# A change to a kernel

A Trainium2 kernel in raw Bass. Each change is traced through the code before it is run; then its result is given, and at the end why.

## The inputs

From the reference program:

~~~python
kernel_name = 'mk_seq_postln_d1_jaxref_r4_5ff5ba'
~~~

The reference program's inputs, by name, type and shape:

~~~text
L0_attn_x: float32 [4, 1024, 512]
L0_attn_wq: float32 [512, 512]
L0_attn_bq: float32 [512]
L0_attn_wk: float32 [512, 512]
L0_attn_bk: float32 [512]
L0_attn_wv: float32 [512, 512]
L0_attn_bv: float32 [512]
L0_attn_wo: float32 [512, 512]
L0_attn_bo: float32 [512]
L0_ffn_gate_w: float32 [8, 512]
L0_ffn_w_gate: float32 [8, 256, 512]
L0_ffn_w_up: float32 [8, 256, 512]
L0_ffn_w_down: float32 [8, 512, 256]
L0_ffn_sh_gate: float32 [512, 512]
L0_ffn_sh_up: float32 [512, 512]
L0_ffn_sh_down: float32 [512, 512]
L0_ffn_se_gate_w: float32 [1, 512]
~~~

## The kernel

This version passes the check below. Parts that the changes do not touch are left out, as marked.

~~~python
from contextlib import ExitStack
import concourse.bass as bass
from concourse import mybir
ALU = mybir.AluOpType
ACT = mybir.ActivationFunctionType
AX = mybir.AxisListType
F32 = mybir.dt.float32
F32R = mybir.dt.float32r
BF16 = mybir.dt.bfloat16
I32 = mybir.dt.int32
U32 = mybir.dt.uint32
P = 128
B, S, D = 4, 1024, 512
# ... lines 14 to 25 left out
BLOCK_PRE = HG * TILES * NHALF
# ... lines 27 to 69 left out
def attention(nc, x, xT, wkqT, wvT, woT, bq, bk, bv, bo, x2, passed):
    inv_rows = nc.dram_tensor("inv_rows", (HG, HALF), F32, kind="Internal").ap()
    with ExitStack() as ctx:
        def sb(name, shape, dt=F32):
            return ctx.enter_context(nc.sbuf_tensor(name, shape, dt))
        def sem(name):
            return ctx.enter_context(nc.semaphore(name))
        ident = sb("ident", [P, P])
# ... lines 78 to 187 left out
        def prologue():
            chunks = [(t, c, None) for t in range(KT) for c in range(C)]
            units = [(0, 0, what) for slot in PLAN for what in slot]
            first = len(chunks) // 4
            yield from chunks[:first]
            done = first
            for i, unit in enumerate(units):
                yield unit
                while done < len(chunks) and (done - first) * len(units) <= i * (len(chunks) - first):
# ... lines 197 to 199 left out
        def _(sp):
# ... lines 201 to 207 left out
            def load_x(b, n, pieces):
                for i in pieces:
# ... lines 210 to 214 left out
                    sp.sem_inc(passed_sp, 1)
                    sp.dma_start(stage[:, i % 2, :],
                                 xT[bass.ds(b, 1), :, c, half * HALF:(half + 1) * HALF].rearrange(
                                     "a p t -> (a p) t")).then_inc(x_in[i % 2], 16)
            def spread(n, par, m=None, between={}):
                sp.wait_ge(proj_free, PROJ * (n + 1))
                sp.sem_inc(passed_sp, 1)
                for h in range(HG):
                    if m is not None:
                        sp.wait_ge(scores_ready, HG * (STEPS * (m + 1) - 1) + h + 1)
                        sp.sem_inc(passed_sp, 1)
# ... lines 226 to 238 left out
            def invert(k, first=False):
# ... lines 240 to 244 left out
                sp.sem_inc(passed_sp, 1)
                if not first:
# ... lines 247 to 249 left out
                sp.sem_inc(passed_sp, 1)
# ... lines 251 to 253 left out
            def body(b, m, g, last):
                if g:
                    invert((b * G + g) * NHALF - 1)
                if g == 0:
                    sp.wait_ge(x2_out[7], 16 * (b + 1))
                    sp.sem_inc(passed_sp, 1)
# ... lines 260 to 277 left out
            def tail(b, last=False):
                sp.wait_ge(sum_done, (b + 1) * SUMS)
                sp.sem_inc(passed_sp, 1)
                first = 2 if last else 0
                sp.dma_start(wo[:, first:C, :], woT[:, first:C, :]).then_inc(wo_in, 16)
                invert((b + 1) * G * NHALF - 1)
                for i in range(KT // 2):
                    sp.dma_start(x_nat[:, 2 * i:2 * i + 2, :],
                                 x[bass.ds(b, 1), 2 * i * P:(2 * i + 2) * P, :].rearrange(
# ... lines 287 to 289 left out
            def store(b, t):
                sp.wait_ge(x2_ready, b * KT + t + 1)
                sp.dma_start(x2[bass.ds(b, 1), t * P:(t + 1) * P, :].rearrange("a p d -> (a p) d"),
                             res_of(t)).then_inc(x2_out[t], 16)
            for t in range(KT):
                sp.sem_inc(x2_out[t], 16)
# ... lines 296 to 322 left out
        def _(pool):
            nc.gpsimd.memset(ident[:], 0.0).then_inc(const_set, 1)
            pool.wait_ge(const_set, 1)
            nc.gpsimd.affine_select(out=ident[:], in_=ident[:], compare_op=ALU.not_equal, fill=1.0, base=0,
# ... lines 327 to 339 left out
            def split_w(n):
                for sel in range(2):
                    pool.wait_ge(w_in[sel], 16 * (n - 1))
                    pool.sem_inc(passed, 1)
                    split(wkq_hi[:, sel], wkq_lo[:, sel], stage[:, sel, :].rearrange("p (c o) -> p c o", c=C),
                          w_high, 2 * n + sel + 1, w_split)
            def split_x(b, chunks):
                for i in chunks:
                    c, half = i % C, i // C
                    pool.wait_ge(x_in[i % 2], 16 * ((b - 1) * (CHUNKS // 2) + i // 2 + 1))
                    pool.sem_inc(passed, 1)
# ... lines 351 to 354 left out
            def normalise(b, g, half):
# ... lines 356 to 358 left out
                nc.gpsimd.tensor_tensor(out, out, rinv, ALU.mult).then_inc(ctx_done, 1)
            def add_bo(b):
                for t in range(KT + 1):
                    if t < KT:
                        pool.wait_ge(xnat_in[t // 2], 16 * (b + 1))
                        nc.gpsimd.tensor_tensor(x_nat[:, t, :], x_nat[:, t, :], bo_bc[:],
                                                ALU.add).then_inc(xbias, 1)
                    if t >= 1:
# ... lines 367 to 371 left out
                        nc.gpsimd.tensor_tensor(shift[:, s, :], minus_mean[:, s, :], rstd[:, s, :],
                                                ALU.mult).then_inc(rstd_made, 1)
# ... lines 374 to 381 left out
            def fold(b, loc):
                i, j = loc // FOLD, loc % FOLD
                for h in range(FOLD_POOL):
# ... lines 385 to 391 left out
                    nc.gpsimd.tensor_tensor(acc[:, h, :], probs[:, (loc - 1) % 2, h, :] if j == 1 else acc[:, h, :],
                                            probs[:, loc % 2, h, :], ALU.add).then_inc(folded, 1)
# ... lines 394 to 413 left out
        def _(pe):
            def three(out, terms, first, last):
                for i, (w, m) in enumerate(terms):
                    done = nc.tensor.matmul(out, w, m, start=first and i == 0, stop=last and i == 2)
# ... lines 418 to 426 left out
            def side_unit(b, m, g, kind, u, place):
# ... lines 428 to 430 left out
                if kind == "proj":
# ... lines 432 to 439 left out
                elif kind == "pre":
# ... lines 441 to 449 left out
                elif kind == "row":
                    pe.wait_ge(side_free, at - SIDE_RING + 1)
                    pe.wait_ge(max_made, NHALF * (m + 1) + u + 1)
                    nc.tensor.transpose(bank[0:HG * TILES, 0:P], max_q[:, u * HG * TILES:(u + 1) * HG * TILES],
                                        ident[:]).then_inc(side_ready, 1)
# ... lines 455 to 500 left out
            def batch(b, last):
                for loc in range(BSTEPS):
                    g = loc // STEPS
                    for slot in range(SLOTS):
# ... lines 505 to 508 left out
                        for kind, u, place in side_in(last, loc, slot):
                            side_unit(b, b * G + g, g, kind, u, place)
# ... lines 511 to 557 left out
        def _(act):
# ... lines 559 to 566 left out
            def side_unit(m, g, kind, u, place):
                if kind == "proj" and u % C == C - 1:
# ... lines 569 to 600 left out
            def batch(b, last):
                for loc in range(BSTEPS):
                    g = loc // STEPS
                    for slot in range(SLOTS):
                        if 1 <= loc < BSTEPS - 1:
                            exps(b, loc + 1, slot)
                        for kind, u, place in side_in(last, loc, slot):
                            side_unit(b * G + g, g, kind, u, place)
# ... lines 609 to 628 left out
            with act.Fori(0, B - 1) as b:
                batch(b, False)
                for t in range(KT):
                    norm(b, t)
                    for loc, h in EXPS_BETWEEN.get(t, ()):
# ... lines 634 to 638 left out
        def _(dve):
            def low(n, u, bank, g):
# ... lines 641 to 645 left out
                nc.vector.scalar_tensor_tensor(out=kq[:, LO[sel], half], in0=bank, scalar=bkq[:, sel, g:g + 1],
                                               in1=kq[:, HI[sel], half].bitcast(F32), op0=ALU.add,
                                               op1=ALU.subtract).then_inc(proj_free, 1)
            def side_unit(m, g, kind, u, place):
                at = base_of(m) + place
                bank = ps_side[:, (base_of(g) + place) % SIDE_RING, :]
                if kind == "low":
                    low(m + 2, u, ps_proj, (g + 2) % G)
                elif kind == "pre":
                    dve.wait_ge(side_ready, at + 1)
                    nc.vector.reduce_max(max_half[:, u // 2, u % 2:u % 2 + 1], bank, AX.X).then_inc(side_free, 1)
                    if u % BLOCK_PRE == BLOCK_PRE - 1:
                        n = HG * TILES
                        part = slice(u // BLOCK_PRE * n, (u // BLOCK_PRE + 1) * n)
                        dve.wait_ge(side_free, at + 1)
                        nc.vector.tensor_reduce(out=max_q[:, part], in_=max_half[:, part], axis=AX.X, op=ALU.max,
                                                negate=True).then_inc(max_made, 1)
                elif kind == "row":
# ... lines 664 to 667 left out
            def invert(k, first=False):
                dve.wait_ge(few_in, 16 * HG * (k + 1))
                if not first:
                    dve.wait_ge(rows_out, 16 * k)
                nc.vector.reciprocal(inv_few[:], sum_few[:]).then_inc(inverted, 1)
            def fold(b, loc):
                i, j = loc // FOLD, loc % FOLD
                for h in range(FOLD_POOL, HG):
# ... lines 676 to 682 left out
                    nc.vector.tensor_tensor(acc[:, h, :], probs[:, (loc - 1) % 2, h, :] if j == 1 else acc[:, h, :],
                                            probs[:, loc % 2, h, :], ALU.add).then_inc(folded_dve, 1)
            def batch(b, last):
                for loc in range(BSTEPS):
                    g = loc // STEPS
                    for slot in range(SLOTS):
                        for kind, u, place in side_in(last, loc, slot):
                            side_unit(b * G + g, g, kind, u, place)
# ... lines 691 to 696 left out
            def v_tile(u, t, bank):
                dve.wait_ge(tail_ready, u + 1)
                nc.vector.tensor_tensor(v_sb[:, t, :], bank, bv_bc[:], ALU.add).then_inc(tail_free, 1)
            def o_tile(u, b, t, bank):
# ... lines 701 to 707 left out
                nc.vector.tensor_tensor(res_of(t), bank, x_nat[:, t, :], ALU.add).then_inc(tail_free, 1)
# ... lines 709 to 714 left out
                nc.vector.tensor_scalar(minus_mean[:, t, :], mv[:, t, 0:1], -1.0, None, ALU.mult)
                nc.vector.tensor_scalar(var_eps[:, t, :], mv[:, t, 1:2], EPS, None, ALU.add).then_inc(var_made, 1)
# ... lines 717 to 750 left out
TT = TOKENS // P
E = 8
H = 256
CH = H // P
NT = 2 * TT + E
SLOTS_ALL = NT * P
# ... lines 757 to 768 left out
def scores(nc, x2, shared, stage, rw, weights_hi_lo, route, sgate_all, ident):
    with ExitStack() as ctx:
        def sb(name, shape, dt=F32):
            return ctx.enter_context(nc.sbuf_tensor(name, shape, dt))
        def sem(name):
            return ctx.enter_context(nc.semaphore(name))
# ... lines 775 to 792 left out
        passed = sem("passed_s")
# ... lines 794 to 797 left out
        def _(sp):
            def load_tile(t, s):
                sp.dma_start(x_t[:, s, :], x2[bass.ds(t * P, P), :]).then_inc(x_in[s], 16)
            sp.wait_ge(rw_zero, 1)
            sp.dma_start(rw_raw[:, :, 0:E + 1], rw).then_inc(rw_in, 16)
# ... lines 803 to 825 left out
        def _(pe):
            def turn(q, s):
# ... lines 828 to 832 left out
                for c in range(C):
                    done = nc.tensor.transpose(ps_t[:, s, c * P:(c + 1) * P], x_t[:, s, c * P:(c + 1) * P], ident[:])
# ... lines 835 to 846 left out
            def back(q, g):
# ... lines 848 to 850 left out
                pe.sem_inc(passed, 1)
                for s in range(4):
                    done = nc.tensor.transpose(ps_b[:, s, :], sT[:, g, s * P:(s + 1) * P], ident[0:RW, 0:RW])
                done.then_inc(back_ready, 1)
            def group(q, g, first, last):
                if first:
# ... lines 857 to 861 left out
                if first:
                    pe.wait_ge(rw_split, 1)
                score(q, g)
                if not first:
# ... lines 866 to 870 left out
        def _(act):
# ... lines 872 to 878 left out
            def group(q, g, first, last):
                if first:
# ... lines 881 to 887 left out
            nc.scalar.activation(th[:], route[:, :, E], ACT.Tanh, scale=0.5).then_inc(th_done, 1)
        @block.vector
        def _(dve):
# ... lines 891 to 894 left out
                    dve.wait_ge(t_hi, 4 * q + s + 1)
                    nc.vector.tensor_tensor(xT_lo[:, g, :, s * P:(s + 1) * P],
                                            ps_t[:, s, :].rearrange("p (c t) -> p c t", c=C),
                                            xT_hi[:, g, :, s * P:(s + 1) * P].bitcast(F32),
                                            ALU.subtract).then_inc(t_lo, 1)
            def take(q, g):
                dve.wait_ge(sc_ready, q + 1)
                if not static(q, 2):
                    dve.wait_ge(back_ready, q - 1)
                nc.vector.tensor_copy(sT[:, g, :], ps_s[0:RW, g, :]).then_inc(sc_taken, 1)
            def read(q):
                dve.wait_ge(back_ready, q + 1)
                nc.vector.tensor_copy(route[:, bass.ds(4 * q, 4), :], ps_b[:, :, 0:E + 1]).then_inc(sc_done, 1)
            def group(q, g, first, last):
                if first:
                    low(q, g)
                if not last:
                    low(q + 1, 1 - g)
                take(q, g)
                if not first:
                    read(q - 1)
                if last:
                    read(q)
            dve.wait_ge(rw_high, 1)
            nc.vector.tensor_tensor(rw_lo[:], rw_raw[:], rw_hi[:].bitcast(F32), ALU.subtract).then_inc(rw_split, 1)
            in_groups(dve, group)
            dve.wait_ge(th_done, 1)
# ... lines 922 to 927 stand in the diff
        made = [(COVER + i - 1, False)] if i else []
        if i < COVER:
            made.append((i, True))
        steps.append(made)
    steps.append([(TT - 1, False)])
    order = [what for step in steps for what in step]
    assert sorted(t for t, _ in order) == list(range(TT))
# ... lines 935 to 941 stand in the diff
        def sem(name):
            return ctx.enter_context(nc.semaphore(name))
        def psum(name, shape):
            return ctx.enter_context(nc.psum_tensor(name, shape, F32))
        x_t = sb("x_t", [P, 4, D])
        xT_hi = sb("xT_hi", [P, 2, C, P], F32R)
        xT_lo = sb("xT_lo", [P, 2, C, P], F32R)
        act_g = sb("act_g", [P, 2, D])
        hid = sb("hid", [P, 2, D])
        hT_hi = sb("hT_hi", [P, 2, C, P], F32R)
        hT_lo = sb("hT_lo", [P, 2, C, P], F32R)
        out_t = sb("out_t", [P, 2, D])
        who_all = sb("who_all", [P, NT], I32)
        x_g = sb("x_g", [P, 4, D])
        e_xT = sb("xT_e", [P, 2, C, P])
        e_act = act_g[:, 0, :].rearrange("p (s h) -> p s h", s=2)
        e_hT = act_g[:, 1, :].rearrange("p (s c t) -> p s c t", s=2, c=CH)
        e_hid = hid[:, 0, :].rearrange("p (s h) -> p s h", s=2)
        y_t = sb("y_t", [P, 4, D])
        expert = sb("expert", [P, TT, E])
        tri = sb("tri", [P, P])
        all_ones = sb("all_ones", [P, P])
        token = sb("token", [P, TT], I32)
        spare = y_t[:].rearrange("p s d -> p (s d)")
        tile_start_i = spare[:, 0:NT * E].rearrange("p (n e) -> p n e", e=E).bitcast(I32)
# ... lines 967 to 974 stand in the diff
        col = [sb(f"col{i}", [P, TT]) for i in range(8)]
        cnt = [sb(f"cnt{i}", [P, E]) for i in range(6)]
# ... lines 977 to 982 stand in the diff
        b_t = gu_sb[:, 4:8, 0, :]
        small = who_all[:].bitcast(F32)
        stats = small[:, 0:24].rearrange("p (s a) -> p s a", s=4)
        mv = small[:, 24:32].rearrange("p (s a) -> p s a", s=4)
        minus_mean, var_eps, rstd, shift_by = [small[:, 32 + 4 * i:36 + 4 * i].rearrange("p (s a) -> p s a", s=4)
                                               for i in range(4)]
        minus_half = sb("minus_half_c", [P, 1])
        ps_t = psum("ps_t", [P, 2, D])
        ps_gu = psum("ps_gu", [P, 2, D])
        ps_hts = psum("ps_hts", [P, 2, D])
# ... lines 993 to 998 stand in the diff
        t_lo = sem("t_lo")
        gu_ready = sem("gu_ready")
        silu_done = sem("silu_done")
        hid_done = sem("hid_done")
        ht_ready = sem("ht_ready")
        ht_hi = sem("ht_hi")
        ht_lo = sem("ht_lo")
        d_ready = sem("d_ready")
# ... lines 1007 to 1023 stand in the diff
        eh_ready = sem("eh_ready")
        esilu_done = sem("esilu_done")
        ehid_done = sem("ehid_done")
        eht_ready = sem("eht_ready")
        eht_done = sem("eht_done")
        ey_ready = sem("ey_ready")
        ey_done = sem("ey_done")
        y_out = [sem(f"y_out{i}") for i in range(4)]
        y_in = [sem(f"y_in{i}") for i in range(4)]
        b_in = [sem(f"b_in{i}") for i in range(4)]
        first_added = sem("first_added")
        added = sem("added")
        stats_made = sem("stats_made")
        aggr_made = sem("c_aggr_made")
        var_made = sem("c_var_made")
        rstd_made = sem("c_rstd_made")
        normal = sem("normal")
        out_done = [sem(f"out_done{i}") for i in range(4)]
        block = ctx.enter_context(nc.Block())
        def turns_of(t, s):
            return 4 * (t - s)
        def expert_pipeline(eng, step):
            step(0, 0)
            for s in range(1, 4):
                step(s, s)
            with eng.Fori(1, NT // 4 - 1) as j:
                for s in range(4):
                    step(4 * j + s, s)
            for s in range(4):
                step(NT - 4 + s, s)
        def is_last(t):
            return isinstance(t, int) and t == NT - 1
        @block.sync
        def _(sp):
            def load_tile(t):
                sp.dma_start(x_t[:, t % 4, :], x2[t * P:(t + 1) * P, :]).then_inc(x_in[t % 4], 16)
            def store_base(t):
                sp.wait_ge(base_done, t + 1)
                sp.dma_start(base[t * P:(t + 1) * P, :], out_t[:, t % 2, :]).then_inc(base_out[t % 2], 16)
            def load_base(t):
                sp.dma_start(b_t[:, t % 4, :], base[t * P:(t + 1) * P, :]).then_inc(b_in[t % 4], 16)
            def store(t):
                q = COMBINE_AT[t]
                sp.wait_ge(normal, q + 1)
# ... lines 1068 to 1084 stand in the diff
                    sp.wait_ge(ey_done, t + 1)
                    sp.dma_start(y[bass.ds(t * P, P), :], y_t[:, s, :]).then_inc(y_out[s], 16)
            for i in range(2):
                sp.wait_ge(base_out[i], 16 * (COVER // 2))
            for t in range(4):
                load_base(t)
            for i in range(TT - COVER):
                t = COVER + i
                if i:
                    for done, _ in COMBINE_STEPS[i - 1]:
                        store(done)
                    if t + 3 < TT:
                        sp.wait_ge(base_done, t)
                        load_tile(t + 3)
                if i + 4 < COVER:
                    sp.wait_ge(first_added, COMBINE_AT[i] + 1)
                    load_base(i + 4)
            for step in COMBINE_STEPS[TT - COVER - 1:]:
                for done, _ in step:
                    store(done)
            for s in range(4):
                sp.wait_ge(out_done[s], 16 * (TT // 4))
        @block.gpsimd
        def _(pool):
            n = [0]
            def after(ins):
                n[0] += 1
                ins.then_inc(made, 1)
                pool.wait_ge(made, n[0])
            after(nc.gpsimd.iota(expert_i, [[0, TT], [1, E]], base=0, channel_multiplier=0))
# ... lines 1115 to 1133 stand in the diff
                    pool.wait_ge(et_ready, t - 3)
                    pool.sem_inc(passed, 1)
                nc.gpsimd.indirect_dma_start(
                    x_g[:, t % 4, :], None, x2, bass.IndirectOffsetOnAxis(ap=who_all[:, t:t + 1].bitcast(U32), axis=0),
                ).then_inc(xg_in[t % 4], 16)
            order = sorted(COMBINE_AT, key=COMBINE_AT.get)
            def gather(q):
                for k in range(2):
                    nc.gpsimd.indirect_dma_start(
                        y_g[:, q % 4, k, :], None, y,
                        bass.IndirectOffsetOnAxis(ap=pos[:, k, order[q]:order[q] + 1].bitcast(U32), axis=0),
                    ).then_inc(y_in[q % 4], 16)
            for s in range(4):
                pool.wait_ge(y_out[s], EXPERT_SLOTS)
            pool.sem_inc(passed, 1)
            for q in range(4):
                gather(q)
            for q in range(TT):
                s = q % 4
                pool.wait_ge(var_made, q + 1)
                nc.gpsimd.tensor_tensor(rstd[:, s, :], var_eps[:, s, :], minus_half[:], ALU.pow).then_inc(rstd_made, 1)
                pool.wait_ge(rstd_made, 2 * q + 1)
                nc.gpsimd.tensor_tensor(shift_by[:, s, :], minus_mean[:, s, :], rstd[:, s, :], ALU.mult).then_inc(rstd_made, 1)
                if q + 4 < TT:
                    gather(q + 4)
        @block.tensor
        def _(pe):
            def turn(t):
# ... lines 1162 to 1165 left out
                if t == COVER:
                    pe.wait_ge(et_done, NT)
                for c in range(C):
                    done = nc.tensor.transpose(ps_t[:, t % 2, c * P:(c + 1) * P],
                                               x_t[:, t % 4, c * P:(c + 1) * P], ident[:])
# ... lines 1171 to 1175 left out
            def up(t):
# ... lines 1177 to 1180 left out
                if t == COVER:
                    pe.wait_ge(ehid_done, NT)
# ... lines 1183 to 1187 left out
            def turn_hidden(t):
# ... lines 1189 to 1192 left out
                if t == COVER:
                    pe.wait_ge(eht_done, NT)
                for c in range(C):
                    done = nc.tensor.transpose(ps_ht[:, c * P:(c + 1) * P], hid[:, t % 2, c * P:(c + 1) * P], ident[:])
                done.then_inc(ht_ready, 1)
            def down(t):
# ... lines 1199 to 1202 left out
                if t == COVER:
                    pe.wait_ge(ey_done, NT)
# ... lines 1205 to 1208 left out
            def expert_turn(t, s):
# ... lines 1210 to 1215 left out
                for c in range(C):
                    done = nc.tensor.transpose(ps_t[:, s % 2, c * P:(c + 1) * P], x_g[:, s, c * P:(c + 1) * P], ident[:])
                done.then_inc(et_ready, 1)
            def expert_up(t, s, e):
                pe.wait_ge(et_done, t + 1)
                if not static(t, 2):
                    pe.wait_ge(ehid_done, t - 1)
                elif t == 0:
                    pe.wait_ge(hid_done, COVER)
                for c in range(C):
                    done = nc.tensor.matmul(ps_gu[:, s % 2, :], e_xT[:, s % 2, c, :],
                                            gu_sb[:, bass.ds(e, 1), c, :].rearrange("p a n -> p (a n)"),
                                            start=c == 0, stop=c == C - 1)
                done.then_inc(eh_ready, 1)
            def expert_turn_hidden(t, s):
                pe.wait_ge(ehid_done, t + 1)
                if not static(t, 2):
                    pe.wait_ge(eht_done, t - 1)
                elif t == 0:
                    pe.wait_ge(ht_hi, COVER)
                    pe.wait_ge(ht_lo, COVER)
                for c in range(CH):
                    done = nc.tensor.transpose(ps_hts[:, s % 2, c * P:(c + 1) * P], e_hid[:, s % 2, c * P:(c + 1) * P], ident[:])
                done.then_inc(eht_ready, 1)
            def expert_down(t, s, e):
                pe.wait_ge(eht_done, t + 1)
                if not static(t, 2):
                    pe.wait_ge(ey_done, t - 1)
                elif t == 0:
                    pe.wait_ge(base_done, COVER)
                for c in range(CH):
                    done = nc.tensor.matmul(ps_d[:, s % 2, :], e_hT[:, s % 2, c, :],
# ... lines 1248 to 1253 stand in the diff
                if first:
                    turn(t)
                up(t)
                if not last:
                    turn(t + 1)
                if not first:
                    down(t - 1)
                turn_hidden(t)
            def expert_step(t, s):
                expert_up(t, s, expert_of(t))
                if not is_last(t):
                    expert_turn(t + 1, (s + 1) % 4)
                if not static(t, 1):
                    expert_down(t - 1, (s - 1) % 4, expert_of(t - 1))
                expert_turn_hidden(t, s)
# ... lines 1269 to 1279 stand in the diff
            pe.wait_ge(expert_known, 1)
            expert_pipeline(pe, expert_step)
            turn(COVER)
            expert_down(NT - 1, 3, expert_of(NT - 1))
            for t in range(COVER, TT):
                up(t)
                if t < TT - 1:
                    turn(t + 1)
                if t > COVER:
                    down(t - 1)
                turn_hidden(t)
            down(TT - 1)
        @block.scalar
        def _(act):
            def x_high(t):
                act.wait_ge(t_ready, t + 1)
                if t >= 2:
                    act.wait_ge(gu_ready, t - 1)
                nc.scalar.activation(xT_hi[:, t % 2], ps_t[:, t % 2, :].rearrange("p (c t) -> p c t", c=C),
                                     ACT.Copy).then_inc(t_hi, 1)
            def gate(t):
                act.wait_ge(gu_ready, t + 1)
                if t >= 2:
                    act.wait_ge(hid_done, t - 1)
                nc.scalar.activation(act_g[:, t % 2, :], ps_gu[:, 0, :], ACT.Silu).then_inc(silu_done, 1)
            def h_high(t):
                act.wait_ge(ht_ready, t + 1)
# ... lines 1307 to 1332 left out
            for t in range(COVER):
# ... lines 1334 to 1337 left out
                if t == 1:
                    act.wait_ge(gap_ready, 1)
                    nc.scalar.activation(col[4][:], col[3][:], ACT.Exp).then_inc(exp_done, 1)
# ... lines 1341 to 1356 left out
        def _(dve):
# ... lines 1358 to 1363 left out
            def hidden(t):
# ... lines 1365 to 1367 left out
                nc.vector.tensor_tensor(hid[:, t % 2, :], act_g[:, t % 2, :], ps_gu[:, 1, :],
                                        ALU.mult).then_inc(hid_done, 1)
# ... lines 1370 to 1375 left out
            def finish(t):
# ... lines 1377 to 1381 left out
                nc.vector.scalar_tensor_tensor(out=out_t[:, t % 2, :], in0=ps_d[:, t % 2, :], scalar=sgate_all[:, t:t + 1],
                                               in1=x_t[:, t % 4, :], op0=ALU.mult, op1=ALU.add).then_inc(base_done, 1)
            def expert_hidden(t, s):
# ... lines 1385 to 1387 left out
                nc.vector.tensor_tensor(e_hid[:, s % 2, :], e_act[:, s % 2, :], ps_gu[:, s % 2, H:2 * H],
                                        ALU.mult).then_inc(ehid_done, 1)
            def expert_h_copy(t, s):
# ... lines 1391 to 1393 left out
                nc.vector.tensor_copy(e_hT[:, s % 2], ps_hts[:, s % 2, 0:H].rearrange("p (c t) -> p c t", c=CH)).then_inc(eht_done, 1)
# ... lines 1395 to 1404 left out
            def combine(t, stored):
# ... lines 1406 to 1412 left out
                nc.vector.scalar_tensor_tensor(out=acc[:, s, :], in0=y_g[:, s, 0, :], scalar=weights[:, 0, t:t + 1],
                                               in1=b_t[:, t % 4, :] if stored else out_t[:, t % 2, :],
                                               op0=ALU.mult, op1=ALU.add).then_inc(first_added, 1)
# ... lines 1416 to 1418 left out
                nc.vector.scalar_tensor_tensor(out=res[:, s, :], in0=y_g[:, s, 1, :], scalar=weights[:, 1, t:t + 1],
                                               in1=acc[:, s, :], op0=ALU.mult, op1=ALU.add).then_inc(added, 1)
# ... lines 1421 to 1425 left out
                nc.vector.tensor_scalar(minus_mean[:, s, :], mv[:, s, 0:1], -1.0, None, ALU.mult)
                nc.vector.tensor_scalar(var_eps[:, s, :], mv[:, s, 1:2], EPS, None, ALU.add).then_inc(var_made, 1)
            n = [0]
            def link(ins):
                n[0] += 1
                ins.then_inc(links, 1)
                dve.wait_ge(links, n[0])
            def over_experts(x):
                return x.unsqueeze(2).broadcast_to((P, TT, E))
            v = nc.vector
            def pick(scores, largest, chosen):
                link(v.tensor_reduce(out=largest[:], in_=scores, axis=AX.X, op=ALU.max))
                link(v.tensor_tensor(big[0], scores, over_experts(largest[:]), ALU.is_equal))
                link(v.scalar_tensor_tensor(out=big[0], in0=big[0], scalar=-float(E), in1=expert[:],
                                            op0=ALU.mult, op1=ALU.add))
                link(v.tensor_reduce(out=col[2][:], in_=big[0], axis=AX.X, op=ALU.min))
                link(v.tensor_scalar(col[2][:], col[2][:], float(E), None, ALU.add))
                link(v.tensor_tensor(chosen, expert[:], over_experts(col[2][:]), ALU.is_equal))
            def first_choice():
                dve.wait_ge(made, 3)
                link(v.tensor_copy(expert[:], expert_i))
                link(v.tensor_copy(tile_start, tile_start_i))
                pick(route[:, :, 0:E], col[0], one[:, 0])
            def second_choice():
                link(v.tensor_scalar(big[1], one[:, 0], -3.0e38, None, ALU.mult))
                link(v.tensor_scalar(big[2], one[:, 0], -3.0e38, 3.0e38, ALU.mult, ALU.add))
                link(v.tensor_tensor(big[1], big[1], big[2], ALU.add))
                link(v.tensor_tensor(big[1], route[:, :, 0:E], big[1], ALU.min))
                pick(big[1], col[1], one[:, 1])
                link(v.tensor_tensor(big[4], one[:, 0], one[:, 1], ALU.add))
                v.tensor_tensor(col[3][:], col[1][:], col[0][:], ALU.subtract).then_inc(gap_ready, 1)
                dve.wait_ge(links, n[0])
                v.tensor_scalar(col[5][:], col[2][:], 0.0, None, ALU.mult).then_inc(visits, 1)
            def count():
                dve.wait_ge(exp_done, 1)
                link(v.tensor_scalar(col[6][:], col[4][:], 1.0, None, ALU.add))
                link(v.reciprocal(weights[:, 0, :], col[6][:]))
                link(v.tensor_tensor(weights[:, 1, :], weights[:, 0, :], col[4][:], ALU.mult))
                dve.wait_ge(counted, 1)
                link(v.tensor_copy(big[0], ps_total.rearrange("p (t e) -> p t e", e=E)))
                src, dst = big[0], big[1]
                first = src
                step = 1
                bufs = [big[1], big[2]]
                while step < TT:
                    dst = bufs[0]
                    bufs.reverse()
                    link(v.tensor_tensor(dst[:, step:, :], src[:, step:, :], src[:, :TT - step, :], ALU.add))
                    link(v.tensor_copy(dst[:, :step, :], src[:, :step, :]))
# ... lines 1475 to 1481 stand in the diff
                link(v.tensor_copy(cnt_i[0][:], cnt[0][:]))
                shift = P.bit_length() - 1
                link(v.tensor_scalar(cnt_i[1][:], cnt_i[0][:], shift, None, ALU.logical_shift_right))
                link(v.tensor_copy(cnt[1][:], cnt_i[1][:]))
                link(v.tensor_scalar(cnt[1][:], cnt[1][:], float(P), None, ALU.mult))
                a, others = cnt[1], [cnt[2], cnt[3]]
                step = 1
                while step < E:
                    b = others[0]
                    others.reverse()
                    link(v.tensor_tensor(b[:, step:], a[:, step:], a[:, :E - step], ALU.add))
                    link(v.tensor_copy(b[:, :step], a[:, :step]))
                    a = b
                    step *= 2
                end = a
                link(v.tensor_tensor(cnt[4][:], end[:], cnt[1][:], ALU.subtract))
                link(v.tensor_tensor(big[3], big[3], cnt[4][:].unsqueeze(1).broadcast_to((P, TT, E)), ALU.add))
                for k in range(2):
                    link(v.tensor_tensor(big[5], big[3], one[:, k], ALU.mult))
                    link(v.tensor_reduce(out=col[7][:], in_=big[5], axis=AX.X, op=ALU.add))
                    link(v.tensor_copy(pos[:, k, :], col[7][:]))
                link(v.tensor_scalar(col_i[0][:], pos[:], P - 1, None, ALU.bitwise_and))
# ... lines 1504 to 1517 stand in the diff
                hidden(t)
                if t < COVER - 1:
                    x_low(t + 1)
                if t:
                    finish(t - 1)
                h_low(t)
                if t == 0:
                    second_choice()
                elif t == 1:
# ... lines 1527 to 1532 stand in the diff
            expert_y_copy(NT - 1, 3)
            for i in range(TT - COVER):
                t = COVER + i
                hidden(t)
                if t < TT - 1:
                    x_low(t + 1)
                if i:
                    finish(t - 1)
                h_low(t)
                for what in COMBINE_STEPS[i]:
                    combine(*what)
            finish(TT - 1)
            for what in COMBINE_STEPS[TT - COVER]:
                combine(*what)
# ... lines 1547 to 1553 stand in the diff
        sgate_all = ctx.enter_context(nc.sbuf_tensor("sgate_all", [P, TT], F32))
        weights = ctx.enter_context(nc.sbuf_tensor("weights", [P, 2, TT], F32))
        pos = ctx.enter_context(nc.sbuf_tensor("pos", [P, 2, TT], I32))
        tile_expert = ctx.enter_context(nc.sbuf_tensor("tile_expert", [P, NT], I32))
        ident_set = ctx.enter_context(nc.semaphore("ident_set"))
        with nc.Block() as block:
            @block.gpsimd
            def _(pool):
                nc.gpsimd.memset(ident[:], 0.0).then_inc(ident_set, 1)
                pool.wait_ge(ident_set, 1)
                nc.gpsimd.affine_select(out=ident[:], in_=ident[:], compare_op=ALU.not_equal, fill=1.0, base=0,
                                        pattern=[[-1, P]], channel_multiplier=1).then_inc(ident_set, 1)
                pool.wait_ge(ident_set, 2)
        gu_sb = ctx.enter_context(nc.sbuf_tensor("gu_sb", [P, E, C, 2 * H], F32))
        wd_sb = ctx.enter_context(nc.sbuf_tensor("wd_sb", [P, E, CH, D], F32))
        sgu_hi, sgu_lo = [ctx.enter_context(nc.sbuf_tensor(f"sgu_{i}", [P, C, 2, D], F32R)) for i in ("hi", "lo")]
        sd_hi, sd_lo = [ctx.enter_context(nc.sbuf_tensor(f"sd_{i}", [P, C, D], F32R)) for i in ("hi", "lo")]
        def weights_hi_lo(k, c):
            return (sd_hi[:, c, :], sd_lo[:, c, :]) if k == 2 else (sgu_hi[:, c, k, :], sgu_lo[:, c, k, :])
# ... lines 1573 to 1579 stand in the diff
        attention(nc, x, xT, wkqT, wvT, woT, bq, bk, bv, bo, x2.rearrange("(b s) d -> b s d", b=B), passed)
        moe(nc, x2, shg, shu, shd, rw, wgu, wd, out, passed)
def kernel(L0_attn_x, L0_attn_wq, L0_attn_bq, L0_attn_wk, L0_attn_bk, L0_attn_wv, L0_attn_bv, L0_attn_wo,
           L0_attn_bo, L0_ffn_gate_w, L0_ffn_w_gate, L0_ffn_w_up, L0_ffn_w_down, L0_ffn_sh_gate, L0_ffn_sh_up,
           L0_ffn_sh_down, L0_ffn_se_gate_w):
    import numpy as np
    import concourse.bacc as bacc
    from concourse.bass_utils import run_bass_kernel_spmd
    def array(a):
        return np.ascontiguousarray(np.asarray(a))
    def turned(w):
        w = np.asarray(w)
        return array(w.T.reshape(-1, P, w.shape[0]).transpose(1, 0, 2))
    x = array(L0_attn_x)
    kq = np.stack([turned(L0_attn_wk), turned(L0_attn_wq)])
    arrays = {
        "x": x,
        "xT": array(x.transpose(0, 2, 1).reshape(B, C, P, S).transpose(0, 2, 1, 3)),
        "wkqT": array(kq.reshape(2, P, C, G, P).transpose(3, 1, 0, 2, 4)),
        "wvT": turned(L0_attn_wv),
        "woT": turned(L0_attn_wo),
        "bq": array(np.asarray(L0_attn_bq).reshape(G, P).T),
        "bk": array(np.asarray(L0_attn_bk).reshape(G, P).T),
        "bv": array(L0_attn_bv),
        "bo": array(L0_attn_bo),
        "shg": turned(L0_ffn_sh_gate),
        "shu": turned(L0_ffn_sh_up),
        "shd": turned(L0_ffn_sh_down),
# ... lines 1608 to 1613 left out
    drams = {n: nc.dram_tensor(n, a.shape, F32, kind="ExternalInput").ap() for n, a in arrays.items()}
    out = nc.dram_tensor("out", (TOKENS, D), F32, kind="ExternalOutput").ap()
# ... lines 1616 to 1618 left out
~~~

## The check

Each version is built for the chip and then run in the instruction-level simulator with its race detector on. The run must end, and the outputs must be finite and agree with the reference within bounds. A version can fail by a data race, a semaphore race, a deadlock, NaN or inf, wrong values, a read of memory that it has not written, or a refusal by the build. The simulator fills memory that was never written with NaN and refuses most reads of bytes that still belong to an earlier tile.

## Change 1, to the kernel above

~~~diff
--- before.py
+++ after.py
@@ -922,6 +922,12 @@
             nc.vector.tensor_scalar(sgate_all[:], th[:], 0.5, 0.5, ALU.mult, ALU.add).then_inc(gate_done, 1)
 COVER = 12
 EXPERT_SLOTS = 16 * (NT // 4)
+TABLE_PARTS = 8
+PART = 2 * TT // TABLE_PARTS
+COUNT_COLUMNS_AFTER = 3
+TABLE_AFTER = {3: (0, 1), 4: (2, 3), 5: (4, 5), 6: (6, 7)}
+LOOK_UP_AFTER = {4: (0, 1), 5: (2, 3), 6: (4, 5), 7: (6, 7)}
+WHO_AFTER = 7
 def combine_plan():
     steps = []
     for i in range(TT - COVER):
@@ -935,7 +941,7 @@
     return steps, {t: q for q, (t, _) in enumerate(order)}
 COMBINE_STEPS, COMBINE_AT = combine_plan()
 def feed_forward(nc, x2, sgu_hi, sgu_lo, sd_hi, sd_lo, wgu, wd, base, y, gu_sb, wd_sb, route, sgate_all, weights, pos,
-                 tile_expert, table, ident, out, passed):
+                 tile_expert, ident, out, passed):
     with ExitStack() as ctx:
         def sb(name, shape, dt=F32):
             return ctx.enter_context(nc.sbuf_tensor(name, shape, dt))
@@ -967,8 +973,7 @@
         tile_start = spare[:, NT * E:2 * NT * E].rearrange("p (n e) -> p n e", e=E)
         ends = spare[:, 2 * NT * E:3 * NT * E].rearrange("p (n e) -> p n e", e=E)
         expert_i = spare[:, 3 * NT * E:3 * NT * E + TT * E].rearrange("p (t e) -> p t e", e=E).bitcast(I32)
-        rows = spare[:, 2 * NT * E:2 * NT * E + 4 * TT].rearrange("p (a k t) -> p a k t", a=2, k=2)
-        zero_table = sb("zero_table", [P, NT], I32)
+        rows = spare[:, 3 * NT * E:3 * NT * E + 4 * TT].rearrange("p (a k t) -> p a k t", a=2, k=2)
         spare_too = x_g[:].rearrange("p s (t e) -> p (s t) e", e=E)
         big = [spare_too[:, i * TT:(i + 1) * TT, :] for i in range(6)]
         one = spare_too[:, 6 * TT:8 * TT, :].rearrange("p (k t) e -> p k t e", k=2)
@@ -977,6 +982,8 @@
         cnt_i = [sb(f"cnt_i{i}", [P, E], I32) for i in range(3)]
         col_i = [sb(f"col_i{i}", [P, 2, TT], I32) for i in range(5)]
         te = spare[:, 0:NT]
+        in_tile = x_g[:].rearrange("p s d -> p (s d)").rearrange("p (i c m) -> p i c m", i=2, c=PART)
+        of_tile = spare[:, NT * E:NT * E + 2 * PART * NT].rearrange("p (i c n) -> p i c n", i=2, c=PART)
         y_g = gu_sb[:, 0:4, 0:2, :]
         acc = gu_sb[:, 0:4, 2, :]
         res = gu_sb[:, 0:4, 3, :]
@@ -993,6 +1000,7 @@
         ps_d = psum("ps_d", [P, 2, D])
         ps_ht = ps_hts[:, 0, :]
         ps_rank, ps_total = ps_hts[:, 1, 0:TT * E], ps_hts[:, 1, TT * E:2 * TT * E]
+        ps_who, ps_count = ps_hts[:, 1, 0:NT], ps_hts[:, 1, P:2 * P]
         x_in = [sem(f"xt_in{i}") for i in range(4)]
         t_ready = sem("t_ready")
         t_hi = sem("t_hi")
@@ -1007,17 +1015,18 @@
         base_done = sem("base_done")
         base_out = [sem("base_out0"), sem("base_out1")]
         made = sem("made")
-        zeroed = sem("zeroed")
         links = sem("links")
         visits = sem("visits")
         counted = sem("counted")
         gap_ready = sem("gap_ready")
         exp_done = sem("exp_done")
-        placed = sem("placed")
         expert_known = sem("expert_known")
-        scattered = sem("scattered")
+        ranked = sem("ranked")
+        columns_made = sem("columns_made")
+        part_made = sem("part_made")
+        part_read = sem("part_read")
         gu_in = sem("gu_in")
-        who_in = sem("who_in")
+        who_known = sem("who_known")
         xg_in = [sem(f"xg_in{i}") for i in range(4)]
         et_ready = sem("et_ready")
         et_done = sem("et_done")
@@ -1068,17 +1077,12 @@
                 sp.dma_start(out[t * P:(t + 1) * P, :], res[:, q % 4, :]).then_inc(out_done[q % 4], 16)
             for t in range(4):
                 load_tile(t)
-            sp.wait_ge(made, 5)
-            sp.dma_start(table.rearrange("(p n) a -> p (n a)", p=P), zero_table[:]).then_inc(zeroed, 16)
             for e in range(E):
                 sp.dma_start(gu_sb[:, e], wgu[e]).then_inc(gu_in, 16)
                 sp.dma_start(wd_sb[:, e], wd[e]).then_inc(gu_in, 16)
             for t in range(COVER):
                 store_base(t)
                 load_tile(t + 4)
-                if t == COVER - 3:
-                    sp.wait_ge(scattered, 16 * 2 * TT)
-                    sp.dma_start(who_all[:], table.rearrange("(p n) a -> p (n a)", p=P)).then_inc(who_in, 16)
             with sp.Fori(0, NT // 4) as j:
                 for s in range(4):
                     t = 4 * j + s
@@ -1115,19 +1119,10 @@
             after(nc.gpsimd.iota(token[:], [[P, TT]], base=0, channel_multiplier=1))
             after(nc.gpsimd.iota(tile_start_i, [[P, NT], [0, E]], base=0, channel_multiplier=0))
             after(nc.gpsimd.memset(all_ones[:], 1.0))
-            after(nc.gpsimd.memset(zero_table[:], 0))
             after(nc.gpsimd.affine_select(out=tri[:], in_=all_ones[:], compare_op=ALU.is_gt, fill=0.0, base=0,
                                           pattern=[[1, P]], channel_multiplier=-1))
             after(nc.gpsimd.memset(minus_half[:], -0.5))
-            pool.wait_ge(placed, 1)
-            pool.wait_ge(zeroed, 16)
-            pool.sem_inc(passed, 1)
-            for t in range(TT):
-                for v in range(2):
-                    nc.gpsimd.indirect_dma_start(
-                        table, bass.IndirectOffsetOnAxis(ap=col_i[4][:, v, t:t + 1].bitcast(U32), axis=0),
-                        token[:, t:t + 1], None).then_inc(scattered, 16)
-            pool.wait_ge(who_in, 16)
+            pool.wait_ge(who_known, 1)
             pool.sem_inc(passed, 1)
             for t in range(NT):
                 if t >= 4:
@@ -1248,6 +1243,12 @@
                                             wd_sb[:, bass.ds(e, 1), c, :].rearrange("p a n -> p (a n)"),
                                             start=c == 0, stop=c == CH - 1)
                 done.then_inc(ey_ready, 1)
+            def look_up(part):
+                pe.wait_ge(part_made, part + 1)
+                for c in range(PART):
+                    done = nc.tensor.matmul(ps_who, in_tile[:, part % 2, c, :], of_tile[:, part % 2, c, :],
+                                            start=part == 0 and c == 0, stop=part == TABLE_PARTS - 1 and c == PART - 1)
+                done.then_inc(part_read, 1)
             def expert_of(t):
                 return pe.value_load(tile_expert[0:1, bass.ds(t, 1)], min_val=0, max_val=E - 1)
             def step(t, first, last):
@@ -1269,11 +1270,16 @@
             for t in range(COVER):
                 step(t, t == 0, t == COVER - 1)
                 if t == 1:
-                    pe.wait_ge(made, 6)
+                    pe.wait_ge(made, 5)
                     pe.wait_ge(visits, 1)
                     flat = big[4].rearrange("p t e -> p (t e)")
                     nc.tensor.matmul(ps_rank, tri[:], flat, start=True, stop=True)
                     nc.tensor.matmul(ps_total, all_ones[:], flat, start=True, stop=True).then_inc(counted, 1)
+                if t == COUNT_COLUMNS_AFTER:
+                    pe.wait_ge(ranked, 1)
+                    nc.tensor.matmul(ps_count, all_ones[:], tri[:], start=True, stop=True).then_inc(columns_made, 1)
+                for part in LOOK_UP_AFTER.get(t, ()):
+                    look_up(part)
             expert_turn(0, 0)
             down(COVER - 1)
             pe.wait_ge(gu_in, 16 * 2 * E)
@@ -1475,7 +1481,8 @@
                     src = dst
                     step *= 2
                 link(v.tensor_tensor(big[3], src[:], first[:], ALU.subtract))
-                link(v.tensor_tensor(big[3], big[3], ps_rank.rearrange("p (t e) -> p t e", e=E), ALU.add))
+                v.tensor_tensor(big[3], big[3], ps_rank.rearrange("p (t e) -> p t e", e=E), ALU.add).then_inc(ranked, 1)
+                dve.wait_ge(ranked, 1)
                 return src
             def positions(src):
                 link(v.tensor_scalar(cnt[0][:], src[:, TT - 1, :], float(P - 1), None, ALU.add))
@@ -1504,14 +1511,27 @@
                 link(v.tensor_scalar(col_i[1][:], pos[:], shift, None, ALU.logical_shift_right))
                 link(v.tensor_copy(rows[:, 0], col_i[0][:]))
                 link(v.tensor_copy(rows[:, 1], col_i[1][:]))
-                link(v.scalar_tensor_tensor(out=rows[:, 0], in0=rows[:, 0], scalar=float(NT), in1=rows[:, 1],
-                                            op0=ALU.mult, op1=ALU.add))
-                v.tensor_copy(col_i[4][:], rows[:, 0]).then_inc(placed, 1)
-                dve.wait_ge(placed, 1)
+                link(v.tensor_copy(col[0][:], token[:]))
                 link(v.tensor_tensor(ends, tile_start, end[:].unsqueeze(1).broadcast_to((P, NT, E)), ALU.is_ge))
                 link(v.tensor_reduce(out=te, in_=ends, axis=AX.X, op=ALU.add))
                 link(v.tensor_scalar(te, te, float(E - 1), None, ALU.min))
                 v.tensor_copy(tile_expert[:], te).then_inc(expert_known, 1)
+                dve.wait_ge(expert_known, 1)
+            def table_part(part):
+                k, first = part * PART // TT, part * PART % TT
+                dve.wait_ge(columns_made, 1)
+                if part >= 2:
+                    dve.wait_ge(part_read, part - 1)
+                v.tensor_tensor(in_tile[:, part % 2], rows[:, 0, k, first:first + PART].unsqueeze(2).broadcast_to((P, PART, P)),
+                                ps_count.unsqueeze(1).broadcast_to((P, PART, P)), ALU.is_equal)
+                for c in range(PART):
+                    t = first + c
+                    done = v.tensor_scalar(of_tile[:, part % 2, c, :], ps_count[:, 0:NT], rows[:, 1, k, t:t + 1],
+                                           col[0][:, t:t + 1], ALU.is_equal, ALU.mult)
+                done.then_inc(part_made, 1)
+            def who():
+                dve.wait_ge(part_read, TABLE_PARTS)
+                v.tensor_copy(who_all[:], ps_who).then_inc(who_known, 1)
             x_low(0)
             first_choice()
             for t in range(COVER):
@@ -1527,6 +1547,10 @@
                     running = count()
                 elif t == 2:
                     positions(running)
+                for part in TABLE_AFTER.get(t, ()):
+                    table_part(part)
+                if t == WHO_AFTER:
+                    who()
             finish(COVER - 1)
             expert_pipeline(dve, expert_step)
             x_low(COVER)
@@ -1547,7 +1571,6 @@
 def moe(nc, x2, shg, shu, shd, rw, wgu, wd, out, passed):
     base = nc.dram_tensor("base", (TOKENS, D), F32, kind="Internal").ap()
     y = nc.dram_tensor("y_slots", (SLOTS_ALL, D), F32, kind="Internal").ap()
-    table = nc.dram_tensor("table", (SLOTS_ALL, 1), I32, kind="Internal").ap()
     with ExitStack() as ctx:
         ident = ctx.enter_context(nc.sbuf_tensor("ident_m", [P, P], F32))
         route = ctx.enter_context(nc.sbuf_tensor("route", [P, TT, E + 1], F32))
@@ -1573,7 +1596,7 @@
         stage = wd_sb[:].rearrange("p e c d -> p (e c) d")[:, 0:3 * C, :].rearrange("p (k c) d -> p k c d", k=3)
         scores(nc, x2, (shg, shu, shd), stage, rw, weights_hi_lo, route, sgate_all, ident)
         feed_forward(nc, x2, sgu_hi, sgu_lo, sd_hi, sd_lo, wgu, wd, base, y, gu_sb, wd_sb, route, sgate_all, weights,
-                     pos, tile_expert, table, ident, out, passed)
+                     pos, tile_expert, ident, out, passed)
 def build(nc, x, xT, wkqT, wvT, woT, bq, bk, bv, bo, shg, shu, shd, rw, wgu, wd, out):
     x2 = nc.dram_tensor("x2", (TOKENS, D), F32, kind="Internal").ap()
     with nc.semaphore("passed") as passed:
~~~

### Trace

1. The diff, hunk by hunk.
- Constants: `TABLE_PARTS = 8`, `PART`, schedule tables; `table` leaves both signatures and `moe`.
- `rows` moves from offset `2*NT*E` to `3*NT*E` of `spare`; `zero_table` goes.
- New aliases: `in_tile` on `x_g`, `of_tile` on `spare` (`y_t`), `ps_who` and `ps_count` in `ps_hts[:, 1]`.
- Semaphores `zeroed`, `placed`, `scattered`, `who_in` go; `ranked`, `columns_made`, `part_made`, `part_read`, `who_known` come.
- SP loses two table DMAs; Pool loses a memset and the scatter, and now waits on `who_known`.
- PE gains `look_up`, the `ps_count` matmul, and `made` 6 becomes 5.
- DVE gains `ranked`, a copy of `token` to `col[0]`, `table_part`, `who`.

2. Numbers. With 4096 tokens, TT = 32, NT = 72, PART = 8, NT*E = 576. `spare` and `x_g` each hold 2048 floats per partition.
- `of_tile`: 576 to 576 + 2·8·72 = 1728. It covers `tile_start` (576–1152) and `ends` (1152–1728).
- `rows`: 1728–1856, on top of `expert_i` (1728–1984).
- `in_tile`: 2·8·128 = 2048, all of `x_g`, so `big[0..5]` and `one`.
All shapes fit their tensors.

3. `made`. Pool increments: `expert_i` 1, `token` 2, `tile_start_i` 3, `all_ones` 4, `tri` 5, `minus_half` 6. PE needs `tri` and `all_ones`: `pe.wait_ge(made, 5)` covers both. DVE's `dve.wait_ge(made, 3)` covers the new read of `token`. The SP wait on `made` went with its DMA; the weight loads after it depend on no Pool result.

4. Do the aliases overwrite live data?
- `rows` over `expert_i`: the last reader is `link(v.tensor_copy(expert[:], expert_i))` in `first_choice`, finished long before `positions` at t = 2.
- `of_tile` and `in_tile`: the last DVE readers of `tile_start`, `ends`, `big[3]`, `big[5]`, `one` are linked instructions of `positions`, which now ends with `dve.wait_ge(expert_known, 1)`. The first `table_part` is at t = 3.
- PE reads `big[4]` in the rank and total matmuls; `dve.wait_ge(counted, 1)` in `count` precedes every table write.
- `col[0]`: its earlier reader is the `col[3]` subtract with `gap_ready`. `count` waits `exp_done`, which ACT raises after `act.wait_ge(gap_ready, 1)`, so the read has ended.

5. `ps_count` against `ps_rank` and `ps_total`. `ps_hts[:, 1]` is one bank of 512 floats. `ps_rank` is columns 0–255, `ps_total` 256–511, `ps_who` 0–71, `ps_count` 128–255. DVE reads `ps_total` under a link, then `ps_rank` with `.then_inc(ranked, 1)`. PE does `pe.wait_ge(ranked, 1)` before the `ps_count` matmul, so both reads are over. The value: `tri[p, m]` is 1 where m − p > 0, and `all_ones.T @ tri` gives column m the value m on every partition. `dve.wait_ge(columns_made, 1)` orders the first read.

6. Accumulation into `ps_who`. The Trainium skill, "PSUM — Partial Sum Buffer", states that a first matmul clears written-bits, not data, over the whole bank. `start` is set only at part 0, c = 0, after the `ps_count` matmul, so `ps_count` keeps its data. Can another start land in the bank between t = 4 and t = 7? `ps_ht` is `ps_hts[:, 0]`, a different bank, and expert transposes into `ps_hts[:, 1]` come after t = 11. The 64 matmuls add `[m == row]·[n == tile]·token`, so `ps_who[m, n]` is the token at slot n·128 + m and 0 for empty slots, as the old table read back with row·NT + tile gave. Tokens up to 4095 are small integers. The arithmetic intends the same result.

7. Ring of two between `table_part` and `look_up`. DVE makes parts (0,1) at t = 3, (2,3) at t = 4, up to (6,7) at t = 6. PE reads (0,1) after its step 4, up to (6,7) after step 7. For part 2, `dve.wait_ge(part_read, 1)` means look-up 0 is done with slot 0; for part 7, `part_read` ≥ 6 means look-up 5 is done with slot 1. The SBUF slots are protected. Within a part, only the last `tensor_scalar` increments `part_made`; the nine writes are disjoint and the same skill page gives the VectorE queue as strict FIFO.

8. Deadlock? DVE at t = 3 waits `columns_made`, which PE raises after its step 3; that step needs `hidden(3)`, `x_low` and `h_low` results that DVE issues before `table_part`. At t = 4, part 2 waits look-up 0, which follows PE step 4 and needs `part_made` ≥ 1 from t = 3. At t = 7, `who` waits `part_read` ≥ 8, which follows PE step 7. Pool blocks on `who_known`, and no printed line before t = 7 needs a later Pool result. The waits inside `turn`, `up`, `down` are left out; the printed ones form no cycle.

9. Does PE write the bank while DVE reads it? `look_up` writes `ps_who` in `ps_hts[:, 1]` on all 128 partitions, and `table_part` reads `ps_count` in the same bank on all 128 partitions.
- t = 4, PE: look-up 0 waits `part_made` ≥ 1 only. Part 1 is not named, though PE step 4 comes first and, through `hid_done` waits in left-out lines, probably follows DVE's t = 3 work.
- Look-up 0 ends and raises `part_read` to 1. PE goes on to look-up 1, whose `pe.wait_ge(part_made, 2)` was met at t = 3, so eight matmuls into the bank start at once.
- The same increment releases `dve.wait_ge(part_read, 1)` for part 2, which reads `ps_count` in one `tensor_tensor` and eight `tensor_scalar` instructions.
- No wait stands between look-up 1 and part 2: part 2 asks for `part_read` ≥ 1, not 2, and look-up 1 asks for `part_made` ≥ 2, not 3.
- The pattern repeats: part 4 with look-up 3 at t = 5, part 6 with look-up 5 at t = 6.
The columns differ (0–71 against 128–255). The skill's PSUM page states that a TensorE write and a VectorE read on one bank and quadrant collide even at disjoint columns, and that guards must go by bank. This pair is unordered on every schedule and is released by one increment.

10. Remaining places. `who` waits `part_read` ≥ 8 before reading `ps_who`. Pool's gathers into `x_g` follow `pool.wait_ge(who_known, 1)`, hence all PE reads of `in_tile`; this replaces the removed `placed`, `zeroed`, `who_in` chain. Expert writes to `y_t` follow those gathers. The expert transpose into `ps_hts[:, 1]` follows gathered data, so `who` has finished. Operands: each new DVE instruction has one PSUM tensor input; both pointer scalars are fp32; matmul operands are fp32 in SBUF with 72 or 128 output columns; the int32 output of `who` lands in SBUF.

11. Weighing. Values, aliases, counts and progress close in steps 3 to 8 and 10. The open fault is step 9: look-up 1 writing and `table_part(2)` reading the bank `ps_hts[:, 1]` with no order between them, first met at t = 4. The residual doubt is whether the detector works by bank rather than by byte. The forecast is a PSUM bank conflict reported as a data race.

Verdict before the run: it fails with a data race (chance of passing: 17 in 100).

### Result

The version failed with a data race.

~~~text
PsumBankConflict: PSUM bank conflict (core 0): DVE READ(ps_hts) and the earlier PE WRITE(ps_hts) both use PSUM bank 5, partitions 0-31, and nothing orders them: the earlier instruction is PE instruction #5383 and engine DVE is only synchronized with PE instructions through #5375.
Prior Instruction I-15364 :  PE Matmult out=[dt.float32@ps_hts_set+512:[[1024, 128], [1, 72]]] in=[dt.float32@y_t_set+1656:[[2048, 128], [1, 72]], dt.float32@x_g_set+1920:[[2048, 128], [1, 128]]] start_tensor_calc=False stop_tensor_calc=False tile_size=(128, 128) tile_position=(0, 0)  update:S[part_read]++1
Current Instruction I-18525 : DVE TensorTensor wait:S[part_read]>=1 out=[dt.float32@x_g_set:[[2048, 128], [1, 1024]]] in=[dt.float32@y_t_set+1744:[[2048, 128], [1, 8], [0, 128]], dt.float32@ps_hts_set+640:[[1024, 128], [0, 8], [1, 128]]] op=AluOpType.is_equal 
~~~

## Trying a fix

Step 9 found this: PE #5383, writing `ps_hts+512` from `y_t+1656`, is look-up 1's last matmul; #5375 ends look-up 0. The DVE read at `ps_hts+640`, with `y_t+1744`, is part 2. A single SBUF copy of `ps_count` before any look-up cures every part.

~~~diff
--- before.py
+++ after.py
@@ -983,4 +983,5 @@
         col_i = [sb(f"col_i{i}", [P, 2, TT], I32) for i in range(5)]
         te = spare[:, 0:NT]
+        columns = spare[:, P:2 * P]
         in_tile = x_g[:].rearrange("p s d -> p (s d)").rearrange("p (i c m) -> p i c m", i=2, c=PART)
         of_tile = spare[:, NT * E:NT * E + 2 * PART * NT].rearrange("p (i c n) -> p i c n", i=2, c=PART)
@@ -1520,12 +1521,14 @@
             def table_part(part):
                 k, first = part * PART // TT, part * PART % TT
-                dve.wait_ge(columns_made, 1)
+                if part == 0:
+                    dve.wait_ge(columns_made, 1)
+                    link(v.tensor_copy(columns, ps_count))
                 if part >= 2:
                     dve.wait_ge(part_read, part - 1)
                 v.tensor_tensor(in_tile[:, part % 2], rows[:, 0, k, first:first + PART].unsqueeze(2).broadcast_to((P, PART, P)),
-                                ps_count.unsqueeze(1).broadcast_to((P, PART, P)), ALU.is_equal)
+                                columns.unsqueeze(1).broadcast_to((P, PART, P)), ALU.is_equal)
                 for c in range(PART):
                     t = first + c
-                    done = v.tensor_scalar(of_tile[:, part % 2, c, :], ps_count[:, 0:NT], rows[:, 1, k, t:t + 1],
+                    done = v.tensor_scalar(of_tile[:, part % 2, c, :], columns[:, 0:NT], rows[:, 1, k, t:t + 1],
                                            col[0][:, t:t + 1], ALU.is_equal, ALU.mult)
                 done.then_inc(part_made, 1)
~~~

The linked copy ends before `part_made` first rises, so every look-up follows the only read of `ps_count`. `columns` takes floats 128 to 255 of `spare`: past `te`, below `of_tile`, over the dead `tile_start_i`. No allocation is added and no wait cycle appears. `who` already waits for all eight look-ups. The main risk is a second fault that the first one hid, perhaps in left-out lines. Chance of passing: 88 in 100.

The patched version passed the check.

The run confirms that the check passes with `ps_count` copied once into SBUF; the patched version was not run on a chip. The patch cures the fault: after the linked copy, `table_part` no longer reads the bank. It keeps the two-slot ring and the overlap of table parts with look-ups, and gives up only 128 dead floats of `spare` and one more linked DVE instruction. The printed lines show no other place to mend.

## Why change 1 failed

The rule that decides the case comes from the message and from the Trainium skill, "PSUM — Partial Sum Buffer": two engines must not use one bank and quadrant at once, even at disjoint columns. By that page a chip would be harmed too when the two overlap: a collision error and wrong reads (not run). Before the change, DVE read this bank only after `counted`, and no table matmul wrote it.

The trace in hindsight. Step 9 decided it and named the exact pair. Three phrases are loose. Step 1 says that `table` leaves both signatures: the diff takes it out of one signature, that of `feed_forward`, and out of the call in `moe`. Step 9 says the pair is released by one increment: only part 2 waits on `part_read`, while look-up 1 follows look-up 0 in the PE queue and waits on `part_made`. Step 10 says each new DVE instruction has one PSUM tensor input: the copy of `token` to `col[0]` has none. The result settles the doubt of step 11: for two engines' accesses to PSUM the detector works by bank and quadrant, not by byte. Step 2 took TT = 32 from `TT = TOKENS // P` without the definition of `TOKENS` printed; the offsets in the message agree with NT = 72 and PART = 8. Step 8 and the remark on part 1 in step 9 rested on left-out waits. The patched version keeps that schedule and ends without deadlock in the simulator, which bears out step 8. It does not test the remark on part 1, because part 1 no longer reads the bank there.

To carry over. When a change lets two engines use one PSUM bank, check each access of the one against every access of the other that can be in flight in the same bank and quadrant, whatever the columns. Here these are the VectorE reads of a lookup operand and the matmuls of an accumulation beside it. A wait that protects a two-slot SBUF ring lags one part behind and does not order the bank.
